# A change to a kernel

A Trainium2 kernel in Tile. Each change is traced through the code before it is run; then its result is given, and at the end why.

## The inputs

From the reference program:

~~~python
kernel_name = 'mk_seq_preln_d1_jaxref_r4_bfeaa9'
_drawn_inputs = setup_inputs
def setup_inputs(seed: int=0):
    np.random.seed(seed)
    _w = jnp.asarray
    def _L0_attn_setup():
        import jax, jax.numpy as jnp
        import numpy as np
        from jax import lax
        DIM = 256
        B, N = (4, 1024)
        def _rmsnorm(x, gamma):
            scale = jnp.asarray(x.shape[-1], x.dtype) ** 0.5
            norm = jnp.sqrt(jnp.sum(x * x, axis=-1, keepdims=True))
            return x / jnp.maximum(norm, 1e-12) * scale * gamma
        key = jax.random.key(seed)
        k1, k2 = jax.random.split(key)
        x = jax.random.normal(k1, (B, N, DIM), dtype=jnp.float32)
        w_qkva = jax.random.normal(k2, (3 * DIM, DIM), dtype=jnp.float32) * DIM ** (-0.5)
        gamma = jnp.ones((DIM,), dtype=jnp.float32)
        return {'x': x, 'w_qkva': w_qkva, 'gamma': gamma}
    _L0_attn_in = _L0_attn_setup()
    def _L0_ffn_setup():
        import jax, jax.numpy as jnp
        import numpy as np
        D_MODEL = 256
        HIDDEN = 1024
        NUM_ROUTED = 7
        TOP_K = 2
        def _swiglu(x_flat, wg, wu, wd):
            g = jnp.einsum('nd,edh->enh', x_flat, wg)
            u = jnp.einsum('nd,edh->enh', x_flat, wu)
            h = jax.nn.silu(g) * u
            return jnp.einsum('enh,ehd->end', h, wd)
        key = jax.random.key(seed)
        ks = jax.random.split(key, 8)
        s = 0.02
        return {'x': jax.random.normal(ks[0], (4, 512, D_MODEL), jnp.float32), 'router_w': jax.random.normal(ks[1], (NUM_ROUTED, D_MODEL), jnp.float32) * s, 'w_gate': jax.random.normal(ks[2], (NUM_ROUTED, D_MODEL, HIDDEN), jnp.float32) * s, 'w_up': jax.random.normal(ks[3], (NUM_ROUTED, D_MODEL, HIDDEN), jnp.float32) * s, 'w_down': jax.random.normal(ks[4], (NUM_ROUTED, HIDDEN, D_MODEL), jnp.float32) * s, 'sw_gate': jax.random.normal(ks[5], (1, D_MODEL, HIDDEN), jnp.float32) * s, 'sw_up': jax.random.normal(ks[6], (1, D_MODEL, HIDDEN), jnp.float32) * s, 'sw_down': jax.random.normal(ks[7], (1, HIDDEN, D_MODEL), jnp.float32) * s}
    _L0_ffn_in = _L0_ffn_setup()
    _d = {'L0_attn_x': _L0_attn_in['x'], 'L0_attn_w_qkva': _L0_attn_in['w_qkva'], 'L0_attn_gamma': _L0_attn_in['gamma'], 'L0_ffn_router_w': _L0_ffn_in['router_w'], 'L0_ffn_w_gate': _L0_ffn_in['w_gate'], 'L0_ffn_w_up': _L0_ffn_in['w_up'], 'L0_ffn_w_down': _L0_ffn_in['w_down'], 'L0_ffn_sw_gate': _L0_ffn_in['sw_gate'], 'L0_ffn_sw_up': _L0_ffn_in['sw_up'], 'L0_ffn_sw_down': _L0_ffn_in['sw_down']}
    _x0 = _d['L0_attn_x']
    _d['L0_attn_x'] = jax.random.normal(jax.random.fold_in(jax.random.key(seed), 1), (4, 1024, 256), dtype=_x0.dtype)
    del _x0
    return _d
def setup_inputs(seed=0):
    import zlib
    import numpy as np
    out = dict(_drawn_inputs(seed))
    spreads = {'L0_attn_gamma': (1.0, 0.2)}
    factors = {'L0_ffn_router_w': 4.691,
     'L0_ffn_w_gate': 3.991,
     'L0_ffn_w_up': 3.944,
     'L0_ffn_w_down': 3.948,
     'L0_ffn_sw_gate': 2.85,
     'L0_ffn_sw_up': 2.817,
     'L0_ffn_sw_down': 2.818}
    for name, (base, spread) in spreads.items():
        noise = np.random.default_rng([zlib.crc32(name.encode()), seed]).standard_normal(out[name].shape)
        drawn = base * np.exp(spread * noise) if base else spread * noise
        out[name] = jnp.asarray(drawn.astype(out[name].dtype))
    for name, factor in factors.items():
        out[name] = (out[name] * factor).astype(out[name].dtype)
    return out
~~~

## The kernel

This version passes the check below.

~~~python
from collections import deque
from contextlib import ExitStack
import concourse.bass as bass
import concourse.tile as tile
from concourse import mybir
from concourse.bass import ts
from concourse.masks import make_identity, make_upper_triangular
from concourse._compat import with_exitstack
FP = mybir.dt.float32
AF = mybir.ActivationFunctionType
ALU = mybir.AluOpType
AX = mybir.AxisListType
P = 128
LN_EPS = 1e-5
NORM2_MIN = 1e-24
@with_exitstack
def kernel_body(
    ctx: ExitStack,
    tc: tile.TileContext,
    x: bass.AP,
    w_qkva: bass.AP,
    gamma: bass.AP,
    router_w: bass.AP,
    w_gate: bass.AP,
    w_up: bass.AP,
    w_down: bass.AP,
    sw_gate: bass.AP,
    sw_up: bass.AP,
    sw_down: bass.AP,
    out: bass.AP,
):
    nc = tc.nc
    B, S, D = x.shape
    E, _, F = w_gate.shape
    ND = D // P
    NF = F // P
    NO = w_qkva.shape[0] // P
    TB = 512
    NT = TB // P
    BPB = S // TB
    NBLK = B * BPB
    NTILE = NBLK * NT
    EARLY = 5
    PLAIN = 3
    LAG = 4
    LA, NA = 512, 12
    LB, NB = 256, 8
    LC, NC = 128, 6
    SLOTS = NA * LA + NB * LB + NC * LC
    NU = 2 * B * S // LC // 2
    places = [(b, j) for j in range(BPB) for b in range(B)]
    x_t = x.rearrange("b (j t p) d -> b j p t d", p=P, t=NT)
    out_t = out.rearrange("b (j t p) d -> b j p t d", p=P, t=NT)
    const = ctx.enter_context(tc.tile_pool(name="const", bufs=1))
    res = ctx.enter_context(tc.tile_pool(name="res", bufs=1))
    work = ctx.enter_context(tc.tile_pool(name="work", bufs=2))
    small = ctx.enter_context(tc.tile_pool(name="small", bufs=2))
    hp = ctx.enter_context(tc.tile_pool(name="hp", bufs=16))
    blk = ctx.enter_context(tc.tile_pool(name="blk", bufs=12))
    wp = ctx.enter_context(tc.tile_pool(name="wp", bufs=2))
    sp = ctx.enter_context(tc.tile_pool(name="sp", bufs=NF // 2))
    ps_mm = ctx.enter_context(tc.tile_pool(name="ps_mm", bufs=6, space=bass.MemoryType.PSUM))
    ps_o = ctx.enter_context(tc.tile_pool(name="ps_o", bufs=2, space=bass.MemoryType.PSUM))
    ordered = {mybir.EngineType.PE, mybir.EngineType.DVE, mybir.EngineType.Activation, mybir.EngineType.SP}
    ctx.enter_context(tc.manual_schedule(engines=ordered))
    xs = tc.dram_tile([SLOTS, D], FP, name="xs")
    ys = tc.dram_tile([SLOTS, D], FP, name="ys")
    FH = F // 2
    NP = NF // 2
    sums_of = tc.dram_tile([(E + 1) * NP, P, 4 * 2 * P], FP, name="sums_of")
    acc = [res.tile([P, NT, D], FP, tag=f"acc{s}", name=f"acc{s}") for s in range(NBLK)]
    xnT = [None] * NBLK
    full = [P, NTILE, E]
    oh = [res.tile(full, FP, tag=f"oh{k}", name=f"oh{k}") for k in range(2)]
    wt = [res.tile([P, NTILE], FP, tag=f"wt{k}", name=f"wt{k}") for k in range(2)]
    lg = res.tile(full, FP, tag="lg", name="lg")
    pre = res.tile(full, FP, tag="pre", name="pre")
    tot = res.tile([P, E, NTILE], FP, tag="tot", name="tot")
    mv2 = res.tile([P, NTILE, 2], FP, tag="mv2", name="mv2")
    roots = res.tile([P, NBLK + 2, 2 * NT], FP, tag="roots", name="roots")
    rstd = {}
    def load_x(s):
        b, j = places[s]
        nc.sync.dma_start(out=acc[s], in_=x_t[b, j])
    for t in range(NT):
        queue = nc.sync if t % 2 == 0 else nc.scalar
        queue.dma_start(out=acc[0][:, t, :], in_=x_t[0, 0][:, t, :])
    gam = const.tile([ND, P], FP, tag="gam", name="gam")
    nc.scalar.dma_start(out=gam, in_=gamma.rearrange("(c p) -> c p", p=P))
    wq = [blk.tile([P, NO // 2, D], FP, tag="blk", name=f"wq{k}") for k in range(2)]
    for k in range(2):
        nc.sync.dma_start(
            out=wq[k], in_=w_qkva.rearrange("(k o p) d -> k p o d", k=2, p=P)[k]
        )
    rw = work.tile([E, D], FP, tag="row", name="rw", bufs=8)
    nc.scalar.dma_start(out=rw, in_=router_w)
    for s in range(1, 4):
        load_x(s)
    def two_matrices(name, gate, up):
        t = wp.tile([P, 2, ND, F], FP, tag="wgu", name=f"wgu{name}")
        for k, w in enumerate((gate, up)):
            nc.sync.dma_start(out=t[:, k], in_=w.rearrange("(c p) f -> p c f", p=P))
        return t
    def third_matrix(name, down):
        t = wp.tile([P, NF, D], FP, tag="wd", name=f"wd{name}")
        nc.sync.dma_start(out=t, in_=down.rearrange("(c p) f -> p c f", p=P))
        return t
    shared = [two_matrices("_s", sw_gate[0], sw_up[0]), third_matrix("_s", sw_down[0])]
    for s in range(4, NBLK):
        load_x(s)
    ident = const.tile([P, P], FP, tag="ident", name="ident")
    make_identity(nc, ident)
    zero = const.tile([P, 1, D], FP, tag="zero", name="zero")
    nc.gpsimd.memset(zero, 0.0)
    zeros = nc.sync.dma_start(
        out=xs.rearrange("(p r) d -> p r d", p=P), in_=zero.to_broadcast([P, SLOTS // P, D])
    )
    below = const.tile([P, P], FP, tag="below", name="below")
    make_upper_triangular(nc, below, val=1.0, diag=False)
    ones = const.tile([P, P], FP, tag="ones", name="ones")
    nc.gpsimd.memset(ones, 1.0)
    prio = const.tile([P, E], FP, tag="prio", name="prio")
    for e in range(E):
        nc.gpsimd.memset(prio[:, e : e + 1], float(E - e))
    step_i = const.tile([P, NU], mybir.dt.int32, tag="step_i", name="step_i")
    nc.gpsimd.iota(step_i, pattern=[[1, NU]], base=0, channel_multiplier=0)
    step = const.tile([P, NU], FP, tag="step", name="step")
    nc.gpsimd.tensor_copy(step, step_i)
    going = const.tile([P, E, NTILE], FP, tag="going", name="going")
    nc.gpsimd.memset(going, 1.0)
    nc.gpsimd.memset(going[:, :, 0:1], 0.0)
    def stats(s, mv, which):
        for t in range(NT):
            st = small.tile([P, 6], FP, tag="st", name=f"st{which}_{s}_{t}", bufs=4)
            nc.vector.bn_stats(st, acc[s][:, t, :])
            nc.vector.bn_aggr(mv[:, t, :], st)
    def normalized(s, t, mv, scale, which):
        xn = work.tile([P, D], FP, tag="row", name=f"xn{which}_{s}_{t}", bufs=8)
        nc.vector.tensor_scalar(
            xn, acc[s][:, t, :], mv[:, t, 0:1], scale[:, t : t + 1], ALU.subtract, ALU.mult
        )
        return xn
    def transposed(xn, s, which):
        dst = blk.tile([P, ND, TB], FP, tag="blk", name=f"T{which}_{s}")
        pts = [ps_mm.tile([P, TB], FP, tag="mm", name=f"pt{which}_{s}_{c}") for c in range(ND)]
        for t in range(NT):
            for c in range(ND):
                nc.tensor.transpose(pts[c][:, ts(t, P)], xn[t][:, ts(c, P)], ident)
        for c in range(ND):
            nc.scalar.copy(dst[:, c, :], pts[c])
        return dst
    xn1, hT, xn2, made, last = {}, {}, {}, {}, {}
    mv1 = {}
    def stats1(s):
        mv1[s] = small.tile([P, NT, 2], FP, tag="mv1", name=f"mv1_{s}", bufs=3)
        stats(s, mv1[s], 1)
    def norm(two, one):
        n = max(one - 2, 0) if one is not None else two
        root = roots[:, n if two is not None else NBLK + one]
        if two is not None:
            nc.vector.tensor_scalar_add(root[:, :NT], mv2[:, ts(two, NT), 1], LN_EPS)
        if one is not None:
            v = mv1[one][:, :, 1]
            nc.vector.tensor_scalar(root[:, NT:], v, LN_EPS, NORM2_MIN / D, ALU.add, ALU.mult)
            nc.vector.tensor_tensor(root[:, NT:], root[:, NT:], v, ALU.max)
        at = slice(0 if two is not None else NT, 2 * NT if one is not None else NT)
        nc.vector.reciprocal(root[:, at], root[:, at])
        nc.scalar.activation(root[:, at], root[:, at], AF.Sqrt)
        if two is not None:
            rstd[two] = root[:, :NT]
            mv = mv2[:, ts(two, NT), :]
            xn2[two] = [normalized(two, t, mv, rstd[two], 2) for t in range(NT)]
        if one is not None:
            xn1[one] = [normalized(one, t, mv1[one], root[:, NT:], 1) for t in range(NT)]
    def turn1(s):
        hT[s] = transposed(xn1.pop(s), s, 1)
    def qkva(s, c):
        b, j = places[s]
        ps = {}
        for k, part in ((2, "a"), (1, "kv"), (0, "q")):
            ps[part] = ps_mm.tile([P, TB], FP, tag="mm", name=f"{part}_{s}_{c}")
            for kc in range(ND):
                nc.tensor.matmul(
                    ps[part],
                    lhsT=wqT[:, kc, ts(k * ND + c, P)],
                    rhs=hT[s][:, kc, :],
                    start=(kc == 0),
                    stop=(kc == ND - 1),
                )
        a = hp.tile([P, TB], FP, tag="h", name=f"a_{s}_{c}")
        nc.scalar.activation(a, ps["a"], AF.Sigmoid)
        y = hp.tile([P, TB], FP, tag="h", name=f"y_{s}_{c}")
        nc.vector.tensor_tensor_scan(
            y, a, ps["kv"], 0.0 if j == 0 else last[b, c], ALU.mult, ALU.add
        )
        qy = hp.tile([P, TB], FP, tag="h", name=f"qy_{s}_{c}")
        nc.vector.tensor_mul(qy, ps["q"], y)
        if j + 1 < BPB:
            last[b, c] = const.tile([P, 1], FP, tag=f"last{b}_{c}", name=f"last{b}_{c}")
            nc.vector.tensor_copy(last[b, c], y[:, TB - 1 : TB])
        made[s, c] = qy
    def residual(s, c):
        qy = made.pop((s, c))
        pt = ps_o.tile([P, NT, P], FP, tag="o", name=f"pt_y{s}_{c}")
        for t in range(NT):
            nc.tensor.transpose(pt[:, t, :], qy[:, ts(t, P)], ident)
        nc.vector.tensor_add(acc[s][:, :, ts(c, P)], pt, acc[s][:, :, ts(c, P)])
    def stats2(s):
        stats(s, mv2[:, ts(s, NT), :], 2)
    def turn2(s):
        xnT[s] = transposed(xn2.pop(s), s, 2)
    def logits(s):
        pl = ps_o.tile([P, NT, E], FP, tag="o", name=f"pl_{s}")
        for t in range(NT):
            for c in range(ND):
                nc.tensor.matmul(
                    pl[:, t, :],
                    lhsT=xnT[s][:, c, ts(t, P)],
                    rhs=rwT[:, c, :],
                    start=(c == 0),
                    stop=(c == ND - 1),
                )
        nc.vector.tensor_copy(lg[:, ts(s, NT), :], pl)
    def weight_sums(e):
        w = shared[0] if e == E else two_matrices(f"_sum{e}", w_gate[e], w_up[e])
        kept = []
        for p in range(NP):
            t = sp.tile([P, 4, 2, P], FP, tag="s", name=f"s_sum{e}_{p}")
            lo, hi = ts(p, P), slice(FH + p * P, FH + (p + 1) * P)
            a11, a12 = w[:, :, 0, lo], w[:, :, 1, lo]
            a21, a22 = w[:, :, 0, hi], w[:, :, 1, hi]
            s1, s2, s3, s4 = (t[:, k] for k in range(4))
            nc.gpsimd.tensor_tensor(s1, a21, a22, ALU.add)
            nc.gpsimd.tensor_tensor(s3, a11, a21, ALU.subtract)
            nc.gpsimd.tensor_tensor(s2, s1, a11, ALU.subtract)
            nc.gpsimd.tensor_tensor(s4, a12, s2, ALU.subtract)
            nc.sync.dma_start(
                out=sums_of[e * NP + p], in_=t.rearrange("p k m f -> p (k m f)")
            )
            kept.append(t)
        return kept
    def route(g, first, n):
        at = slice(first, first + n)
        part = [P, n, E]
        prio_b = prio.unsqueeze(1).broadcast_to(part)
        def largest(logits, k):
            m = small.tile([P, n], FP, tag=f"m{k}", name=f"m{k}_{g}")
            nc.vector.tensor_reduce(m, logits, AX.X, ALU.max)
            hot = oh[k][:, at, :]
            nc.vector.tensor_tensor(hot, logits, m.unsqueeze(2).broadcast_to(part), ALU.is_equal)
            nc.vector.tensor_mul(hot, hot, prio_b)
            mp = small.tile([P, n], FP, tag=f"mp{k}", name=f"mp{k}_{g}")
            nc.vector.tensor_reduce(mp, hot, AX.X, ALU.max)
            nc.vector.tensor_tensor(hot, hot, mp.unsqueeze(2).broadcast_to(part), ALU.is_equal)
            return m, hot
        m1, oh1 = largest(lg[:, at, :], 0)
        rest = small.tile(part, FP, tag="rest", name=f"rest_{g}")
        nc.vector.scalar_tensor_tensor(rest, oh1, -3.0e38, lg[:, at, :], ALU.mult, ALU.add)
        yield
        m2, oh2 = largest(rest, 1)
        dm = small.tile([P, n], FP, tag="dm", name=f"dm_{g}")
        nc.vector.tensor_sub(dm, m1, m2)
        nc.scalar.activation(wt[0][:, at], dm, AF.Sigmoid)
        nc.scalar.activation(wt[1][:, at], dm, AF.Sigmoid, scale=-1.0)
        both = small.tile(part, FP, tag="both", name=f"both_{g}")
        nc.vector.tensor_add(both, oh1, oh2)
        yield
        yield
        for what, lhsT in (("pre", below), ("tot", ones)):
            ps = ps_o.tile(part, FP, tag="o", name=f"p{what}_{g}")
            nc.tensor.matmul(ps, lhsT=lhsT, rhs=both, start=True, stop=True)
            if what == "pre":
                nc.vector.tensor_copy(pre[:, at, :], ps)
            else:
                nc.vector.tensor_copy(tot[:, :, at].rearrange("p e t -> p t e"), ps)
    def row(name, shape=None):
        shape = shape or [P, E]
        if shape[0] == P and len(shape) == 3 and shape[1] * shape[2] > D // 4:
            return work.tile(shape, FP, tag="row", name=name, bufs=8)
        return small.tile(shape, FP, tag=name, name=name, bufs=1)
    def scan(name, src, keep, shape):
        flat = (lambda v: v.rearrange("p a b -> p (a b)")) if len(shape) == 3 else (lambda v: v)
        t = row(name, shape)
        nc.vector.tensor_tensor_scan(flat(t), flat(keep), flat(src), 0.0, ALU.mult, ALU.add)
        return t
    def over(name, n, size, first, k):
        bounds = row(f"{name}_b", [P, k])
        nc.vector.tensor_scalar(bounds, step[:, :k], float(size), float(first), ALU.mult, ALU.add)
        cmp = row(f"{name}_c", [P, E, k])
        nc.vector.tensor_tensor(
            cmp,
            n.unsqueeze(2).broadcast_to([P, E, k]),
            bounds.unsqueeze(1).broadcast_to([P, E, k]),
            ALU.is_gt,
        )
        r = row(name)
        nc.vector.tensor_reduce(r, cmp, AX.X, ALU.add)
        return r
    def owner(name, ends, k):
        cmp = row(f"{name}_c", [P, k, E])
        nc.vector.tensor_tensor(
            cmp,
            ends.unsqueeze(1).broadcast_to([P, k, E]),
            step[:, :k].unsqueeze(2).broadcast_to([P, k, E]),
            ALU.is_le,
        )
        r = row(name, [P, k])
        nc.vector.tensor_reduce(r, cmp, AX.X, ALU.add)
        nc.vector.tensor_scalar_min(r, r, float(E - 1))
        whole = small.tile([P, k], mybir.dt.int32, tag=f"{name}_i", name=f"{name}_i", bufs=1)
        nc.vector.tensor_copy(whole, r)
        return whole
    to, own = [], {}
    def places_of_tokens():
        upto = scan("upto", tot, going, [P, E, NTILE])
        count = row("count")
        nc.vector.tensor_copy(count, upto[:, :, NTILE - 1])
        c = over("c", count, LC, 0, NU)
        yield
        half_c = over("half_c", c, 2, 1, NU // 2)
        odd = row("odd")
        nc.vector.scalar_tensor_tensor(odd, half_c, -2.0, c, ALU.mult, ALU.add)
        nodd = row("nodd", [P, 1])
        nc.vector.tensor_reduce(nodd, odd, AX.X, ALU.add)
        nc.vector.tensor_scalar(nodd, nodd, E - 0.5, None, ALU.is_gt)
        nc.vector.tensor_add(c[:, E - 1 : E], c[:, E - 1 : E], nodd)
        yield
        def ends(name, v):
            e = scan(f"{name}_end", v, ones[:, :E], [P, E])
            s = row(f"{name}_start")
            nc.vector.tensor_sub(s, e, v)
            return s, e
        def granted(name, v, n):
            s, _ = ends(f"{name}_want", v)
            g = row(name)
            nc.vector.tensor_scalar(g, s, -1.0, float(n), ALU.mult, ALU.add)
            nc.vector.tensor_scalar_max(g, g, 0.0)
            nc.vector.tensor_tensor(g, g, v, ALU.min)
            return g, *ends(name, g)
        na, sa, ea = granted("na", over("fa", c, 4, 3, NU // 4), NA)
        left = row("left")
        nc.vector.scalar_tensor_tensor(left, na, -4.0, c, ALU.mult, ALU.add)
        nb, sb, eb = granted("nb", over("fb", left, 2, 1, NU // 2), NB)
        yield
        last_ = row("last")
        nc.vector.scalar_tensor_tensor(last_, nb, -2.0, left, ALU.mult, ALU.add)
        sc, ec = ends("nc", last_)
        base = row("base")
        nc.vector.tensor_scalar_mul(base, sa, float(LA))
        bound = [row("bound0"), row("bound1")]
        nc.vector.tensor_scalar_mul(bound[0], na, float(LA))
        nc.vector.scalar_tensor_tensor(bound[1], nb, float(LB), bound[0], ALU.mult, ALU.add)
        shift = [row("shift0"), row("shift1")]
        at_b = row("at_b")
        nc.vector.tensor_scalar(at_b, sb, float(LB), float(NA * LA), ALU.mult, ALU.add)
        nc.vector.tensor_sub(at_b, at_b, bound[0])
        nc.vector.tensor_sub(shift[0], at_b, base)
        at_c = row("at_c")
        nc.vector.tensor_scalar(
            at_c, sc, float(LC), float(NA * LA + NB * LB), ALU.mult, ALU.add
        )
        nc.vector.tensor_sub(at_c, at_c, bound[1])
        nc.vector.tensor_sub(shift[1], at_c, at_b)
        yield
        def wide(v):
            return v.unsqueeze(1).broadcast_to(full)
        nc.vector.tensor_sub(upto, upto, tot)
        rank = row("rank", full)
        nc.vector.tensor_add(rank, pre, upto.rearrange("p e t -> p t e"))
        slot = row("slot", full)
        nc.vector.tensor_add(slot, rank, wide(base))
        for k in range(2):
            more = row("more", full)
            nc.vector.tensor_tensor(more, rank, wide(bound[k]), ALU.is_ge)
            nc.vector.tensor_mul(more, more, wide(shift[k]))
            nc.vector.tensor_add(slot, slot, more)
            if k == 0:
                yield
        for k in range(2):
            nc.vector.tensor_mul(oh[k], oh[k], slot)
            r = row(f"slot{k}", [P, NTILE])
            nc.vector.tensor_reduce(r, oh[k], AX.X, ALU.add)
            whole = res.tile([P, NTILE], mybir.dt.int32, tag=f"to{k}", name=f"to{k}")
            nc.vector.tensor_copy(whole, r)
            to.append(whole)
        yield
        own["a"] = owner("own_a", ea, NA)
        own["b"] = owner("own_b", eb, NB)
        own["c"] = owner("own_c", ec, NC)
    sent = []
    def behind(later, earlier):
        wait = mybir.DependencyInfo(mybir.DependencyClass.Sync, mybir.DependencyReason.DATA)
        tc.add_manual_dep(later.ins, earlier.ins.name, wait)
    def scatter(q):
        s, t = divmod(q, NT)
        xn = work.tile([P, D], FP, tag="row", name=f"xo_{q}", bufs=8)
        nc.vector.tensor_scalar(
            xn, acc[s][:, t, :], mv2[:, q, 0:1], rstd[s][:, t : t + 1], ALU.subtract, ALU.mult
        )
        for k in range(2):
            ins = nc.gpsimd.indirect_dma_start(
                out=xs,
                out_offset=bass.IndirectOffsetOnAxis(ap=to[k][:, q : q + 1], axis=0),
                in_=xn,
                in_offset=None,
            )
            tc.declare_no_dep(ins.ins, group="slots", reason="rows of different slots")
            tc.add_to_no_dep_group("slots", ins.ins)
            behind(ins, zeros)
            sent.append(ins)
        if t == NT - 1:
            scattered.add(s)
            sums_back(s)
    scattered, sums = set(), {}
    def sums_back(s):
        if s in scattered and s in sums:
            nc.vector.tensor_copy(acc[s], sums.pop(s))
    class Job:
        n = TB
        n_hidden, n_output = NF, NT
        turn_at = NF - 2
        out_after = range(NF)
        def load_weights(self):
            pass
        def load_rows(self):
            pass
        def load_sums(self, p):
            pass
        def load_last(self):
            pass
        def turn(self):
            pass
        def end(self):
            pass
        def hidden(self, f):
            n = self.n
            if f == 0:
                self.h = []
            ps = []
            for m, what in enumerate("gu"):
                ps.append(ps_mm.tile([P, TB], FP, tag="mm", name=f"{what}_{self.name}_{f}"))
                for c in range(ND):
                    nc.tensor.matmul(
                        ps[-1][:, :n],
                        lhsT=self.w[0][:, m, c, ts(f, P)],
                        rhs=self.x[:, c, :n],
                        start=(c == 0),
                        stop=(c == ND - 1),
                    )
            self.swiglu(*ps, f, n)
        def swiglu(self, pg, pu, f, n):
            sg = hp.tile([P, TB], FP, tag="h", name=f"sg_{self.name}_{f}")
            nc.scalar.activation(sg[:, :n], pg[:, :n], AF.Silu)
            h = hp.tile([P, TB], FP, tag="h", name=f"h_{self.name}_{f}")
            nc.vector.tensor_mul(h[:, :n], pu[:, :n], sg[:, :n])
            self.h.append(h)
        def output(self, t):
            po = ps_o.tile([P, D], FP, tag="o", name=f"o_{self.name}_{t}")
            for f in range(NF):
                nc.tensor.matmul(
                    po,
                    lhsT=self.h[f][:, ts(t, P)],
                    rhs=self.w[1][:, f, :],
                    start=(f == 0),
                    stop=(f == NF - 1),
                )
            self.take(po, t)
    class Shared(Job):
        def __init__(self, s):
            self.s, self.name, self.w = s, f"s{s}", shared
            if s == EARLY - 1:
                self.turn_at = self.n_hidden - 1
        x = property(lambda self: xnT[self.s])
        def swiglu(self, pg, pu, f, n):
            sg = hp.tile([P, TB], FP, tag="h", name=f"sg_{self.name}_{f}")
            nc.scalar.activation(sg, pg, AF.Sigmoid)
            nc.vector.tensor_mul(sg, pg, sg)
            h = hp.tile([P, TB], FP, tag="h", name=f"h_{self.name}_{f}")
            nc.vector.tensor_mul(h, pu, sg)
            self.h.append(h)
        def take(self, po, t):
            s = self.s
            if t == 0:
                self.sum = acc[s] if s in scattered else None
                if self.sum is None:
                    self.sum = blk.tile([P, NT, D], FP, tag="blk", name=f"sum{s}")
            nc.vector.tensor_add(self.sum[:, t, :], po, acc[s][:, t, :])
            if self.sum is not acc[s] and t == NT - 1:
                sums[s] = self.sum
                sums_back(s)
    class Big(Job):
        n_hidden, turn_at, out_after = 2 * NP, NP, range(0, 2 * NP, 2)
        def token_sums(self):
            half = self.n // 2
            t = blk.tile([P, 4, TB // 2], FP, tag="blk", name=f"t_{self.name}")[:, :, :half]
            b11, b12 = self.x[:, 0, :half], self.x[:, 0, half : self.n]
            b21, b22 = self.x[:, 1, :half], self.x[:, 1, half : self.n]
            nc.vector.tensor_sub(t[:, 0], b12, b11)
            nc.vector.tensor_sub(t[:, 1], b22, t[:, 0])
            nc.vector.tensor_sub(t[:, 2], b22, b12)
            nc.vector.tensor_sub(t[:, 3], b21, t[:, 1])
            self.b = {"11": b11, "21": b21, "22": b22}
            self.b.update((f"t{k + 1}", t[:, k]) for k in range(4))
        def product(self, to, p, a, b, more=False):
            lo, hi = ts(p, P), slice(FH + p * P, FH + (p + 1) * P)
            for m in range(2):
                w = self.w[0][:, m]
                if a[0] == "s":
                    lhsT = self.sums_[p][:, int(a[1]) - 1, m]
                else:
                    lhsT = {"11": w[:, 0, lo], "12": w[:, 1, lo], "22": w[:, 1, hi]}[a]
                nc.tensor.matmul(
                    to[:, m, :],
                    lhsT=lhsT,
                    rhs=self.b[b],
                    start=not more and m == 0,
                    stop=True,
                    skip_group_check=True,
                )
        def bank(self, what, p):
            t = ps_mm.tile([P, 2, TB // 2], FP, tag="mm", name=f"{what}_{self.name}_{p}")
            return t[:, :, : self.n // 2]
        def row(self, what, p):
            t = hp.tile([P, 2, TB // 2], FP, tag="h", name=f"{what}_{self.name}_{p}")
            return t[:, :, : self.n // 2]
        def first(self, p):
            c11, s2t2 = self.bank("c11", p), self.bank("st", p)
            self.product(c11, p, "11", "11")
            self.product(s2t2, p, "s2", "t2")
            v = self.row("v", p)
            nc.scalar.copy(v, s2t2)
            nc.vector.tensor_add(v, c11, v)
            self.c11[p], self.v[p] = c11, v
        def hidden(self, k):
            p, second = divmod(k, 2)
            half, n = self.n // 2, self.n
            if k == 0:
                self.h, self.c11, self.v, self.part = [None] * NF, {}, {}, {}
                self.first(0)
            if not second:
                c12, c21 = self.bank("c12", p), self.bank("c21", p)
                self.product(c12, p, "s1", "t1")
                self.product(c21, p, "s3", "t3")
                lo, hi = (
                    blk.tile([P, 2, TB], FP, tag="blk", name=f"gu{r}_{self.name}_{p}")
                    for r in range(2)
                )
                w = self.row("w", p)
                nc.vector.tensor_add(w, c12, self.v[p])
                nc.vector.tensor_add(hi[:, :, half:n], c21, w)
                self.part[p] = c12, c21, lo, hi
                if p + 1 < NP:
                    self.first(p + 1)
                if p:
                    self.finish(p - 1)
            else:
                c12, c21, lo, hi = self.part[p]
                c11 = self.c11[p]
                self.product(c11, p, "12", "21", more=True)
                self.product(c12, p, "s4", "22", more=True)
                self.product(c21, p, "22", "t4", more=True)
                nc.scalar.copy(lo[:, :, :half], c11)
                nc.vector.tensor_add(lo[:, :, half:n], c12, self.v[p])
                nc.vector.tensor_add(hi[:, :, :half], c21, self.v[p])
                if p + 1 == NP:
                    self.finish(p)
        def finish(self, p):
            n = self.n
            for r, gu in enumerate(self.part.pop(p)[2:]):
                f = p + r * NP
                sg = hp.tile([P, TB], FP, tag="h", name=f"sg_{self.name}_{f}")
                self.silu(sg[:, :n], gu[:, 0, :n])
                h = hp.tile([P, TB], FP, tag="h", name=f"h_{self.name}_{f}")
                nc.vector.tensor_mul(h[:, :n], gu[:, 1, :n], sg[:, :n])
                self.h[f] = h
        def silu(self, to, g):
            nc.scalar.activation(to, g, AF.Silu)
        def sums_from(self, p, e):
            if p == 0:
                self.sums_ = []
            t = sp.tile([P, 4, 2, P], FP, tag="s", name=f"s_{self.name}_{p}")
            nc.sync.dma_start(out=t.rearrange("p k m f -> p (k m f)"), in_=e)
            self.sums_.append(t)
    class SharedBig(Big, Shared):
        def load_sums(self, p):
            self.sums_ = kept
        def turn(self):
            self.token_sums()
    class Late(Big):
        def __init__(self, s, before):
            self.s, self.name, self.before = s, f"s{s}", before
            if s == NBLK - 1:
                self.out_after = (2, 4, 6)
        x = property(lambda self: xnT[self.s])
        def load_weights(self):
            if self.before:
                self.w = self.before.w
            else:
                self.w = [two_matrices("_l", sw_gate[0], sw_up[0])]
        def load_sums(self, p):
            if self.before:
                self.sums_ = self.before.sums_
            else:
                self.sums_from(p, sums_of[E * NP + p])
        def load_last(self):
            if not self.before:
                self.w.append(third_matrix("_l", sw_down[0]))
        def turn(self):
            self.token_sums()
        def take(self, po, t):
            nc.vector.tensor_add(acc[self.s][:, t, :], po, acc[self.s][:, t, :])
            arrived(self.s, t)
    class Routed(Job):
        def __init__(self, name, kind, at, n, first):
            self.name, self.kind, self.at, self.n = f"_{name}", kind, at, n
            self.nt = self.n_output = n // P
            self.rows = slice(first, first + n)
            self.done = False
        def load_weights(self):
            name, own_ = self.name, own[self.kind]
            self.e = nc.sync.value_load(
                own_[0:1, self.at : self.at + 1], min_val=0, max_val=E - 1
            )
            w = wp.tile([P, 2, ND, F], FP, tag="wgu", name=f"wgu{name}")
            for m, matrix in enumerate((w_gate, w_up)):
                nc.sync.dma_start(
                    out=w[:, m],
                    in_=matrix[bass.ds(self.e, 1)].rearrange("e (c p) f -> p (e c) f", p=P),
                )
            self.w = [w]
        def load_rows(self):
            self.xr = blk.tile([P, NT, D], FP, tag="blk", name=f"x{self.name}")
            load = nc.sync.dma_start(
                out=self.xr[:, : self.nt, :],
                in_=xs[self.rows, :].rearrange("(p t) d -> p t d", t=self.nt),
            )
            if self is routed[0]:
                for ins in sent:
                    behind(load, ins)
        def load_last(self):
            wd = wp.tile([P, NF, D], FP, tag="wd", name=f"wd{self.name}")
            nc.sync.dma_start(
                out=wd, in_=w_down[bass.ds(self.e, 1)].rearrange("e (c p) f -> p (e c) f", p=P)
            )
            self.w.append(wd)
        def turn(self):
            self.x = blk.tile([P, ND, TB], FP, tag="blk", name=f"xT{self.name}")
            for c in range(ND):
                pt = ps_o.tile([P, TB], FP, tag="o", name=f"pt_x{self.name}_{c}")
                for t in range(self.nt):
                    nc.tensor.transpose(pt[:, ts(t, P)], self.xr[:, t, ts(c, P)], ident)
                nc.scalar.copy(self.x[:, c, : self.n], pt[:, : self.n])
        def take(self, po, t):
            if t == 0:
                self.y = blk.tile([P, NT, D], FP, tag="blk", name=f"y{self.name}")
            nc.scalar.copy(self.y[:, t, :], po)
        def end(self):
            nc.sync.dma_start(
                out=ys[self.rows, :].rearrange("(p t) d -> p t d", t=self.nt),
                in_=self.y[:, : self.nt, :],
            )
            self.done = True
    class Large(Routed, Big):
        def load_sums(self, p):
            at = sums_of[bass.ds(self.e * NP + p, 1)]
            self.sums_from(p, at.rearrange("e p r -> p (e r)"))
        def turn(self):
            super().turn()
            self.token_sums()
    class Small(Routed):
        n_hidden, turn_at = F // TB, F // TB - 1
        def __init__(self, *args):
            super().__init__(*args)
            self.n_output = 2
        def hidden(self, f):
            if f == 0:
                self.h = []
            ps = []
            for m, what in enumerate("gu"):
                ps.append(ps_mm.tile([P, TB], FP, tag="mm", name=f"{what}_{self.name}_{f}"))
                for c in range(ND):
                    nc.tensor.matmul(
                        ps[-1],
                        lhsT=self.x[:, c, :P],
                        rhs=self.w[0][:, m, c, ts(f, TB)],
                        start=(c == 0),
                        stop=(c == ND - 1),
                    )
            self.swiglu(*ps, f, TB)
        def output(self, t):
            if t == 0:
                rows, self.h = self.h, []
                for k, h in enumerate(rows):
                    pt = ps_o.tile([P, TB], FP, tag="o", name=f"pt_h{self.name}_{k}")
                    for f in range(TB // P):
                        nc.tensor.transpose(pt[:, ts(f, P)], h[:, ts(f, P)], ident)
                    hT_ = hp.tile([P, TB], FP, tag="h", name=f"hT_{self.name}_{k}")
                    nc.scalar.copy(hT_, pt)
                    self.h += [hT_[:, ts(f, P)] for f in range(TB // P)]
            else:
                super().output(0)
    def pieces(jobs):
        before = None
        for n, job in enumerate(jobs):
            after = jobs[n + 1] if n + 1 < len(jobs) else Job()
            if after is not routed[0]:
                after.load_rows()
                after.load_weights()
                if not isinstance(job, Big):
                    for p in range(NP):
                        after.load_sums(p)
            left = before.n_output if before else 0
            for f in range(job.n_hidden):
                job.hidden(f)
                if f == job.turn_at:
                    after.turn()
                if isinstance(job, Big) and f % 2 and after is not routed[0]:
                    after.load_sums(f // 2)
                yield
                last_f = f + 1 == job.n_hidden
                while left and (last_f or f in job.out_after):
                    before.output(before.n_output - left)
                    left -= 1
                    if not left:
                        before.end()
                        if after is not routed[0]:
                            after.load_last()
                    yield
                    if not last_f:
                        break
            if not before and after is not routed[0]:
                after.load_last()
            before = job
        for t in range(before.n_output):
            before.output(t)
            if t + 1 == before.n_output:
                before.end()
            yield
    def gather(q, k):
        yg = work.tile([P, D], FP, tag="row", name=f"yg{q}_{k}", bufs=8)
        nc.gpsimd.indirect_dma_start(
            out=yg,
            out_offset=None,
            in_=ys,
            in_offset=bass.IndirectOffsetOnAxis(ap=to[k][:, q : q + 1], axis=0),
        )
        return yg
    def add_rows(q):
        s, t = divmod(q, NT)
        for k in range(2):
            yg = gather(q, k)
            nc.vector.scalar_tensor_tensor(
                acc[s][:, t, :], yg, wt[k][:, q : q + 1], acc[s][:, t, :], ALU.mult, ALU.add
            )
    stats1(0)
    norm(None, 0)
    gamT = const.tile([P, ND], FP, tag="gamT", name="gamT")
    pt = ps_o.tile([P, TB], FP, tag="o", name="pt_gam")
    nc.tensor.transpose(pt[:, :ND], gam, ident[:ND, :ND])
    nc.scalar.copy(gamT, pt[:, :ND])
    wqT = const.tile([P, ND, NO * P], FP, tag="wqT", name="wqT")
    for o in range(0, NO, 3):
        for c in range(ND):
            pt = ps_mm.tile([P, TB], FP, tag="mm", name=f"pt_w{c}_{o}")
            for k in range(3):
                nc.tensor.transpose(pt[:, ts(k, P)], wq[o // 3][:, k, ts(c, P)], ident)
            nc.scalar.mul(wqT[:, c, o * P : (o + 3) * P], pt[:, : 3 * P], gamT[:, c : c + 1])
    turn1(0)
    rwT = const.tile([P, ND, E], FP, tag="rwT", name="rwT")
    for c in range(ND):
        pt = ps_o.tile([P, TB], FP, tag="o", name=f"pt_rw{c}")
        nc.tensor.transpose(pt[:, :E], rw[:, ts(c, P)], ident[:E, :E])
        nc.vector.tensor_copy(rwT[:, c, :], pt[:, :E])
    stats1(1)
    norm(None, 1)
    early = [(Shared if s < PLAIN else SharedBig)(s) for s in range(EARLY)]
    late = []
    for s in range(EARLY, NBLK):
        late.append(Late(s, late[-1] if late else None))
    a = [Large(f"a{k}", "a", k, LA, k * LA) for k in range(NA)]
    b = [Large(f"b{k}", "b", k, LB, NA * LA + k * LB) for k in range(NB)]
    c = [Small(f"c{k}", "c", k, LC, NA * LA + NB * LB + k * LC) for k in range(NC)]
    short = [x for k in range(NC) for x in (c[k], b[k])] + b[NC:]
    routed = [x for pair in zip(short, a) for x in pair] + short[NA:]
    work_left = pieces(early + routed + late)
    def fill(n):
        for _ in range(n):
            next(work_left)
            next(routing, None)
    def drain():
        for _ in routing:
            next(work_left)
    groups = {4: (0, 4 * NT), 7: (4 * NT, 3 * NT), NBLK: (7 * NT, NT)}
    routing = iter(())
    for s in range(NBLK + 1):
        if s < NBLK:
            qkva(s, 0)
        else:
            fill(2)
        if s > 0:
            turn2(s - 1)
        if s < NBLK:
            qkva(s, 1)
        else:
            fill(1)
        if s > 0:
            logits(s - 1)
        if s in groups:
            drain()
            routing = route(s, *groups[s])
        if s < NBLK:
            residual(s, 0)
        if s + 1 < NBLK:
            turn1(s + 1)
        if s + 2 < NBLK:
            stats1(s + 2)
        if 1 < s < NBLK:
            fill(1)
        if s < NBLK:
            residual(s, 1)
            stats2(s)
            norm(s, s + 2 if s + 2 < NBLK else None)
        if 1 < s < NBLK:
            fill(1)
        if s < NBLK:
            kept = weight_sums(s)
    drain()
    routing = places_of_tokens()
    drain()
    routed[0].load_weights()
    routed[0].load_last()
    for q in range(NTILE):
        scatter(q)
        if q % 8:
            fill(1)
    routed[0].load_rows()
    due = {(s, t): 2 if s >= EARLY else 1 for s in range(NBLK) for t in range(NT)}
    def arrived(s, t):
        due[s, t] -= 1
        b, j = places[s]
        if s == NBLK - 1:
            if not due[s, t]:
                nc.sync.dma_start(out=out_t[b, j][:, t, :], in_=acc[s][:, t, :])
        elif not any(due[s, k] for k in range(NT)):
            nc.sync.dma_start(out=out_t[b, j], in_=acc[s])
    waiting = deque(range(NTILE))
    n = 0
    for _ in work_left:
        if not routed[-1].done:
            continue
        n += 1
        if n > LAG:
            for _ in range(2 if n % 8 == 0 else 1):
                if waiting:
                    q = waiting.popleft()
                    add_rows(q)
                    arrived(*divmod(q, NT))
    while waiting:
        q = waiting.popleft()
        add_rows(q)
        arrived(*divmod(q, NT))
_INS = [
    "L0_attn_x",
    "L0_attn_w_qkva",
    "L0_attn_gamma",
    "L0_ffn_router_w",
    "L0_ffn_w_gate",
    "L0_ffn_w_up",
    "L0_ffn_w_down",
    "L0_ffn_sw_gate",
    "L0_ffn_sw_up",
    "L0_ffn_sw_down",
]
_OUTS = [((4, 1024, 256), "float32")]
def kernel(**inputs):
    import numpy as _np
    import concourse.bacc as _bacc
    import concourse.tile as _tile
    from concourse import mybir as _mybir
    from concourse.bass_utils import run_bass_kernel_spmd as _run
    nc = _bacc.Bacc("TRN2", target_bir_lowering=False, num_devices=1)
    arrays, args = {}, []
    for name in _INS:
        a = _np.ascontiguousarray(inputs[name])
        arrays[f"in_{name}_dram"] = a
        args.append(nc.dram_tensor(f"in_{name}_dram", a.shape, _mybir.dt.from_np(a.dtype), kind="ExternalInput").ap())
    for i, (shape, dtype) in enumerate(_OUTS):
        dt = _mybir.dt.from_np(_np.dtype(dtype))
        args.append(nc.dram_tensor(f"out_{i}_dram", shape, dt, kind="ExternalOutput").ap())
    with _tile.TileContext(nc) as tc:
        kernel_body(tc, *args)
    r = _run(nc, [arrays], core_ids=[0])
    got = tuple(r.results[0][f"out_{i}_dram"] for i in range(len(_OUTS)))
    return got[0]
~~~

## The check

Each version is built for the chip and then run in the instruction-level simulator with its race detector on. The run must end, and the outputs must be finite and agree with the reference within bounds. A version can fail by a data race, a semaphore race, a deadlock, NaN or inf, wrong values, a read of memory that it has not written, or a refusal by the build. The simulator fills memory that was never written with NaN and refuses most reads of bytes that still belong to an earlier tile. Tile gives a tile its slot at its first write; tiles of one tag take their slots in the order in which the code first writes them, while other ready work may be reordered; a deadlock over slots is found when the kernel is built. The race detector takes semaphore waits and drains, with what follows from them, as order. Queue order serves between TensorE's matmuls and transposes, except in the row-tile case below; on another engine it does not order a compute instruction's write after an earlier compute instruction's read, whatever the distance. It also counts as data races, when nothing orders them, two engines on one PSUM bank and 32-partition quadrant, reads included; two matmuls from different row tiles of one tiling mode into one bank and quadrant; and two Pool instructions in which different Q7 cores both read or both write the same 16 partitions, the cores being counted from each operand's start partition. A wait on an engine's compute instruction covers its earlier compute instructions. Most reads of SBUF or PSUM bytes last written under another tensor's name are refused, padding included.

## Change 1, to the kernel above

~~~diff
--- before.py
+++ after.py
@@ -41,11 +41,11 @@
     NBLK = B * BPB
     NTILE = NBLK * NT
     EARLY = 5
-    PLAIN = 3
     LAG = 4
     LA, NA = 512, 12
     LB, NB = 256, 8
     LC, NC = 128, 6
+    NS = 3
     SLOTS = NA * LA + NB * LB + NC * LC
     NU = 2 * B * S // LC // 2
     places = [(b, j) for j in range(BPB) for b in range(B)]
@@ -387,6 +387,9 @@
         own["a"] = owner("own_a", ea, NA)
         own["b"] = owner("own_b", eb, NB)
         own["c"] = owner("own_c", ec, NC)
+        taken = small.tile([P, 1], mybir.dt.int32, tag="taken", name="taken", bufs=1)
+        nc.vector.tensor_copy(taken, ec[:, E - 1 : E])
+        own["taken"] = taken
     sent = []
     def behind(later, earlier):
         wait = mybir.DependencyInfo(mybir.DependencyClass.Sync, mybir.DependencyReason.DATA)
@@ -420,6 +423,7 @@
         n_hidden, n_output = NF, NT
         turn_at = NF - 2
         out_after = range(NF)
+        common = None
         def load_weights(self):
             pass
         def load_rows(self):
@@ -432,6 +436,12 @@
             pass
         def end(self):
             pass
+        def tile(self, pool, shape, tag, what):
+            if self.common is None:
+                return pool.tile(shape, FP, tag=tag, name=f"{what}_{self.name}")
+            if what not in self.common:
+                self.common[what] = pool.tile(shape, FP, tag=tag, name=f"{what}_spare")
+            return self.common[what]
         def hidden(self, f):
             n = self.n
             if f == 0:
@@ -449,9 +459,9 @@
                     )
             self.swiglu(*ps, f, n)
         def swiglu(self, pg, pu, f, n):
-            sg = hp.tile([P, TB], FP, tag="h", name=f"sg_{self.name}_{f}")
+            sg = self.tile(hp, [P, TB], "h", f"sg{f}")
             nc.scalar.activation(sg[:, :n], pg[:, :n], AF.Silu)
-            h = hp.tile([P, TB], FP, tag="h", name=f"h_{self.name}_{f}")
+            h = self.tile(hp, [P, TB], "h", f"h{f}")
             nc.vector.tensor_mul(h[:, :n], pu[:, :n], sg[:, :n])
             self.h.append(h)
         def output(self, t):
@@ -581,11 +591,6 @@
             t = sp.tile([P, 4, 2, P], FP, tag="s", name=f"s_{self.name}_{p}")
             nc.sync.dma_start(out=t.rearrange("p k m f -> p (k m f)"), in_=e)
             self.sums_.append(t)
-    class SharedBig(Big, Shared):
-        def load_sums(self, p):
-            self.sums_ = kept
-        def turn(self):
-            self.token_sums()
     class Late(Big):
         def __init__(self, s, before):
             self.s, self.name, self.before = s, f"s{s}", before
@@ -617,11 +622,11 @@
             self.rows = slice(first, first + n)
             self.done = False
         def load_weights(self):
-            name, own_ = self.name, own[self.kind]
+            own_ = own[self.kind]
             self.e = nc.sync.value_load(
                 own_[0:1, self.at : self.at + 1], min_val=0, max_val=E - 1
             )
-            w = wp.tile([P, 2, ND, F], FP, tag="wgu", name=f"wgu{name}")
+            w = self.tile(wp, [P, 2, ND, F], "wgu", "wgu")
             for m, matrix in enumerate((w_gate, w_up)):
                 nc.sync.dma_start(
                     out=w[:, m],
@@ -629,7 +634,7 @@
                 )
             self.w = [w]
         def load_rows(self):
-            self.xr = blk.tile([P, NT, D], FP, tag="blk", name=f"x{self.name}")
+            self.xr = self.tile(blk, [P, NT, D], "blk", "x")
             load = nc.sync.dma_start(
                 out=self.xr[:, : self.nt, :],
                 in_=xs[self.rows, :].rearrange("(p t) d -> p t d", t=self.nt),
@@ -644,7 +649,7 @@
             )
             self.w.append(wd)
         def turn(self):
-            self.x = blk.tile([P, ND, TB], FP, tag="blk", name=f"xT{self.name}")
+            self.x = self.tile(blk, [P, ND, TB], "blk", "xT")
             for c in range(ND):
                 pt = ps_o.tile([P, TB], FP, tag="o", name=f"pt_x{self.name}_{c}")
                 for t in range(self.nt):
@@ -652,7 +657,7 @@
                 nc.scalar.copy(self.x[:, c, : self.n], pt[:, : self.n])
         def take(self, po, t):
             if t == 0:
-                self.y = blk.tile([P, NT, D], FP, tag="blk", name=f"y{self.name}")
+                self.y = self.tile(blk, [P, NT, D], "blk", "y")
             nc.scalar.copy(self.y[:, t, :], po)
         def end(self):
             nc.sync.dma_start(
@@ -672,6 +677,16 @@
         def __init__(self, *args):
             super().__init__(*args)
             self.n_output = 2
+        def whole(self):
+            self.load_rows()
+            self.load_weights()
+            self.load_last()
+            self.turn()
+            for f in range(self.n_hidden):
+                self.hidden(f)
+            for t in range(self.n_output):
+                self.output(t)
+            self.end()
         def hidden(self, f):
             if f == 0:
                 self.h = []
@@ -694,21 +709,28 @@
                     pt = ps_o.tile([P, TB], FP, tag="o", name=f"pt_h{self.name}_{k}")
                     for f in range(TB // P):
                         nc.tensor.transpose(pt[:, ts(f, P)], h[:, ts(f, P)], ident)
-                    hT_ = hp.tile([P, TB], FP, tag="h", name=f"hT_{self.name}_{k}")
+                    hT_ = self.tile(hp, [P, TB], "h", f"hT{k}")
                     nc.scalar.copy(hT_, pt)
                     self.h += [hT_[:, ts(f, P)] for f in range(TB // P)]
             else:
                 super().output(0)
+    def spare_blocks():
+        taken = nc.values_load(own["taken"][0:1, 0:1], min_val=0, max_val=NC)
+        with tc.If(taken > NS, preferred_fallthrough_block=False):
+            for job in spare:
+                job.whole()
     def pieces(jobs):
         before = None
+        def load(job, after):
+            after.load_rows()
+            after.load_weights()
+            if not isinstance(job, Big):
+                for p in range(NP):
+                    after.load_sums(p)
         for n, job in enumerate(jobs):
             after = jobs[n + 1] if n + 1 < len(jobs) else Job()
-            if after is not routed[0]:
-                after.load_rows()
-                after.load_weights()
-                if not isinstance(job, Big):
-                    for p in range(NP):
-                        after.load_sums(p)
+            if after is not routed[0] and job is not b[0]:
+                load(job, after)
             left = before.n_output if before else 0
             for f in range(job.n_hidden):
                 job.hidden(f)
@@ -723,6 +745,9 @@
                     left -= 1
                     if not left:
                         before.end()
+                        if job is b[0]:
+                            spare_blocks()
+                            load(job, after)
                         if after is not routed[0]:
                             after.load_last()
                     yield
@@ -773,15 +798,19 @@
         nc.vector.tensor_copy(rwT[:, c, :], pt[:, :E])
     stats1(1)
     norm(None, 1)
-    early = [(Shared if s < PLAIN else SharedBig)(s) for s in range(EARLY)]
+    early = [Shared(s) for s in range(EARLY)]
     late = []
     for s in range(EARLY, NBLK):
         late.append(Late(s, late[-1] if late else None))
     a = [Large(f"a{k}", "a", k, LA, k * LA) for k in range(NA)]
-    b = [Large(f"b{k}", "b", k, LB, NA * LA + k * LB) for k in range(NB)]
+    b = [Routed(f"b{k}", "b", k, LB, NA * LA + k * LB) for k in range(NB)]
     c = [Small(f"c{k}", "c", k, LC, NA * LA + NB * LB + k * LC) for k in range(NC)]
-    short = [x for k in range(NC) for x in (c[k], b[k])] + b[NC:]
-    routed = [x for pair in zip(short, a) for x in pair] + short[NA:]
+    tiles = {}
+    c, spare = c[:NS], c[NS:]
+    for job in spare:
+        job.common = tiles
+    routed = [c[0], a[0], c[1], a[1], c[2], b[0]]
+    routed += [x for pair in zip(b[1:], a[2:]) for x in pair] + a[NB + 1 :]
     work_left = pieces(early + routed + late)
     def fill(n):
         for _ in range(n):
~~~

### Trace

1. The hunks, in order.
- `PLAIN` is removed and `NS = 3` is added.
- New int32 tile `taken` in `small` (`bufs=1`), copied from `ec[:, E - 1 : E]`.
- `Job.common` and `Job.tile`: spare jobs share one tile per `what`.
- `swiglu`: `sg` and `h` (tag "h", 16 slots) come from `self.tile`.
- `SharedBig` is removed.
- `load_weights`, `load_rows`, `turn`, `take`: `wgu` (2 slots) and `x`, `xT`, `y` (tag "blk", 12 slots) come from `self.tile`. `load_last` is unchanged (tag "wd", 2 slots).
- `Small.whole` is new; `hT_` comes from `self.tile`.
- `spare_blocks`: `values_load` and a `tc.If` around c3..c5.
- `pieces`: the load for the job after `b[0]` moves behind `spare_blocks()`.
- `early` is all `Shared`, `b` is plain `Routed`, and `routed` is reordered.

2. The job list. `routed` starts c0, a0, c1, a1, c2, b0. `zip(b[1:], a[2:])` gives 7 pairs, b1,a2 up to b7,a8. `a[9:]` adds a9..a11. Every a and b job appears once, and c3..c5 run only as spares.

3. The count of pieces. A `Shared` job yields 8 times for hidden and 4 times for the previous outputs, as `SharedBig` did with `n_hidden = 2 * NP = 8`. The five early jobs give 8 + 4·12 = 56 yields. Consumption: 12 fills for s = 2..7, 3 at s = 8, and 28 in the scatter loop make 43. The drains add 1 (s = 7: fills at s = 4, 5 already exhaust route 4, so 0; s = 8: route 7 has used 2 fills at s = 7 and 3 at s = 8, so 0), which corrects that 1 to 0. The last route adds 3 and `places_of_tokens` adds 6. The total is 52. Job s4 runs from yield 45 to 56, interleaved as hidden, output for f = 0..3 (45–52). `turn_at = 7` for s4, so `c0.turn()` comes after `routed[0].load_rows()`.

4. Does removing `SharedBig` leave a reader short? `weight_sums(s)` still runs for s = 0..7 = E and writes `sums_of`. `Late` reads `sums_of[E * NP + p]`. `kept` now has only its DMA reader, so the "s" slots free earlier. Shared s3 and s4 read `xnT[3]` and `xnT[4]`, which `turn2` wrote long before.

5. The point of the `If`. With job b0 and before c2, `left = 2` and `out_after = range(NF)`. f = 0 emits `c2.output(0)`. f = 1 emits `c2.output(1)`, then `before.end()`, `spare_blocks()`, `load(b0, b1)` and `b1.load_last()`. `b1.turn()` comes at f = 6, after its rows are loaded. b1 is not `Big`, so `load_sums` on b1 is the empty base method. In later pairs, a `Large` after a plain b gets four sums at once: 4 tiles in `sp` with `bufs = 4`, freed by the previous Large's hidden steps, which are already emitted.

6. Slots of "wgu" at the `If`. b0's tile is live, since hidden f = 2..7 still read it. c2's tile has had its last reader, hidden 1. The spare tile `wgu_spare` takes that slot, and all three spares rewrite it. Each rewrite is a DMA after matmul reads of one tile, a dependency that Tile tracks. After the block, b1's `wgu` needs a slot. b0 still holds one, so it takes the spare's slot once the block ends. Two slots are enough, which is why the load was moved.

7. Slots of "wd" at the `If`. Who holds them? `b0.load_last()` was emitted during job c2, when a1's outputs finished, so b0's `wd` is live until job b1. c2's `wd` had its last read in `c2.output(1)`, so one slot is free. Inside the block `load_last` calls `wp.tile` afresh three times: wd_c3, wd_c4, wd_c5. wd_c3 takes the free slot. wd_c4 needs wd_c3 released. Its readers are the 8 matmuls of `c3.output(1)`, which come earlier in program order on TensorE and depend on nothing of c4. The DMA for wd_c4 sits on the SP queue behind `c3.end()` and c4's other loads, none of which wait on c4. No cycle forms if a tile's slot is freed inside the block. PSUM tiles behave likewise: each spare makes 4 "mm" tiles, 12 in all against 6 slots, and 2 + 2 + 1 = 5 "o" tiles, 15 against 2. No PSUM tile is live across the block: `po` of c2 was copied by `take`, and b0's g/u banks were read by `swiglu`. How the builder frees slots within a conditional block is not among the printed lines.

8. Slots of "h" and "blk". Live "h" tiles at the block are b0's h0 and h1; c2's hT tiles are finished. The spares add sg0, h0, sg1, h1, hT0, hT1, making 8 of 16. Live "blk" tiles are xnT5..7 for the late jobs, b0's xT, possibly c2's y under its store, and the three spare tiles: 8 of 12.

9. Reuse of the shared tiles. c4 writes `sg0` after c3's multiply read it, `hT0` after c3's output matmuls, and `y` after c3's store to `ys`. All are accesses to one tile under one name. Each spare writes before it reads: `xr[:, :1]` before the transpose, `x[:, c, :128]` before `lhsT=self.x[:, c, :P]`, `y[:, 0]` before `end`. No spare tile is read outside the block.

10. Is the condition right? `ec[:, E-1]` is the inclusive sum of `last_`, the number of C blocks in use. Blocks 0..2 always run, and blocks 3..5 run when `taken > 3`. When skipped, no `to` index points at rows 8576..8959 (6144 + 2048 + 384 = 8576), so `gather` fetches only rows written. The copy to int32 on VectorE matches the one in `owner`. `taken` is written at the end of `places_of_tokens`, long before `values_load`. Can it exceed `max_val=NC`? The slot plan is unchanged and already bounded by NC.

11. DRAM ordering. Spare loads of `xs` come after c0's load, which carries `behind(load, ins)` for every scatter. They are issued later on SP, whose waits have passed. `declare_no_dep` concerns the "slots" group only. The spare stores to `ys` cover rows apart from the other jobs, and gathers begin after `routed[-1].done` (a11). With 8192 assignments over 7 experts, about 1170 each, most experts take two A blocks; `left` and NB decide whether the branch is taken, and both paths trace clean.

12. Registers. `b0.e` was used up by `load_last` before the block. Each spare's `e` is loaded and used inside it. b1's `e` is loaded after it.

13. b as plain `Routed` with n = 256. `hidden` writes `ps[:, :256]`, `swiglu` covers `:n`, and `output` reads `ts(t, P)` for t = 0, 1 only. During a Large job with `out_after` 0, 2, 4, 6, b's two outputs come at f = 0 and 2. b's 8 h tiles stay live until then, beside v0, w0, v1, w1, v2 and `finish(0)` at k = 2. That is 8 + v0 (freed at k = 1) + a few, with sg tiles short-lived, under 16. b1 after b0: 8 old h tiles plus 2 new pairs make 12.

14. Weighing. No printed line gives a certain fault. The riskiest new accesses are wd_c4 and wd_c5 cycling through one free slot inside the `If`; they close on `super().output(0)`, which reads each before the next load. The slot pressure on "wgu" closes on `job is not b[0]`. The remaining risk is a build deadlock or refusal over the conditional block. The forecast is a pass.

Verdict before the run: it passes the check (chance of passing: 66 in 100).

### Result

The version deadlocked.

~~~text
DeadlockException: Deadlock detected!
Tile wd_c3_3277 (needed by I-3262, BassTileConditionalBlock from kernel.py::719) is waiting for a slot of tag 'wd' of pool 'wp' (bufs=2); only 1 of that tag's slots is held (by wd_b0_3200), but this control-flow block can't start until as many are free as its body uses.
If the tiles on a line above must be live at the same time, raise bufs= for their tag or give some of them another tag.
  line 919, in kernel: with _tile.TileContext(nc) as tc:
~~~

## Trying a fix

The message names `wd_c3_3277`, tag 'wd' of `wp`, bufs=2. The conditional block cannot start until as many slots are free as its body uses; one is held, by `wd_b0_3200`. `spare_blocks()` runs while b0 is at f = 1, so b0's outputs still have to read that tile, after the block. `Small.whole` calls `load_last` for c3, c4 and c5, which takes three fresh tiles where `wgu` takes one, so the body likely counts for both slots. Step 7 had these holders but let wd_c4 reuse wd_c3's slot inside the block. The change set this off by leaving `wp.tile` in `load_last`. The repair must make the body need one 'wd' slot, as `self.tile` does; more bufs would only buy space. The unshared PSUM tags "mm" and "o" have no holder that outlives the block's start.

~~~diff
--- before.py
+++ after.py
@@ -644,5 +644,5 @@
                     behind(load, ins)
         def load_last(self):
-            wd = wp.tile([P, NF, D], FP, tag="wd", name=f"wd{self.name}")
+            wd = self.tile(wp, [P, NF, D], "wd", "wd")
             nc.sync.dma_start(
                 out=wd, in_=w_down[bass.ds(self.e, 1)].rearrange("e (c p) f -> p (e c) f", p=P)
~~~

The three spares now share one `wd_spare`, so the body needs one slot: the one that c2 gives up after `c2.output(1)`. Tile makes c4's load wait for c3's matmuls on the same tile, and b1 takes the slot after the block. What remains is PSUM: 12 "mm" tiles over 6 slots and 15 "o" tiles over 2. All those slots come free before the block, so a pass is likely unless every tile counts as a separate slot. Chance of passing: 84 in 100.

The patched version passed the check.

The run confirms that one shared tile lets the block start, and that 12 "mm" tiles over 6 slots can pass; nothing ran on a chip. How the body's slots are counted stays open. The patch cures the fault. "The repair must make the body need one 'wd' slot" is too strong: the message also names more bufs or another tag; either would cost SBUF, and neither was run.

## Why change 1 failed

The rule comes from the message: a conditional block starts only when its whole demand on a tag for fresh tiles is free, so a slot held by another tile whose last reader comes after the block can never be part of that demand. Before the change no conditional block existed, and each down-projection tile waited only for readers already emitted.

On a chip. The build stops while the instructions are being ordered, so no program exists and nothing reaches a chip.

The trace in hindsight. Step 7 had the right tiles and counts, but closed on a condition: "No cycle forms if a tile's slot is freed inside the block." That was assumed, and step 14 turned it into a closure: "they close on `super().output(0)`". That line orders reads before reuse, but does not show that the block can start with one free slot.

The printed diff gave the sign. `wgu`, `x`, `xT`, `y`, `sg`, `h` and `hT` were all routed through `self.tile`, and the load for b1 was moved behind the block. Of the spares' SBUF tiles, only the one in `load_last` was left out, as step 1 noted, in an equally tight two-slot tag.

"PSUM tiles behave likewise" was a poor comparison: no PSUM tile is held across the block, whereas `wd_b0` is.

To carry over. When a change puts work inside a `tc.If`, find each pool tag with slots held by tiles whose readers come after the block, and count the body's fresh tiles of that tag against `bufs` minus those slots. A tag with no such holder can pass with more body tiles than slots: the patched version still allocates 12 "mm" tiles in the block against 6 slots. Do not assume that several body tiles can cycle through a single free slot while an outside tile holds the other.
